# A change to a kernel

A Trainium2 kernel in raw Bass. Each change is traced through the code before it is run; then its result is given, and at the end why.

## The inputs

From the reference program:

~~~python
kernel_name = 'mk_flamingo_gated_d1_seqx_r4_15d10f'
~~~

The reference program's inputs, by name, type and shape:

~~~text
x: float32 [8, 100, 1024]
ctx_4096: float32 [8, 361, 1024]
g_xattn: float32 [1]
g_ffn: float32 [1]
L0_xattn_Wq: float32 [1024, 4096]
L0_xattn_Wk: float32 [1024, 1024]
L0_xattn_Wv: float32 [1024, 1024]
L0_xattn_Wo: float32 [4096, 1024]
L0_xattn_q_norm_w: float32 [128]
L0_xattn_k_norm_w: float32 [128]
L0_ffn_router_w: float32 [8, 1024]
L0_ffn_router_b: float32 [8]
L0_ffn_A: float32 [8, 16, 1024]
L0_ffn_Bm: float32 [8, 1024, 16]
~~~

## The kernel

This version passes the check below. Parts that the changes do not touch are left out, as marked.

~~~python
from contextlib import ExitStack
import numpy as np
import concourse.bass as bass
from concourse import mybir
F32 = mybir.dt.float32
F32R = mybir.dt.float32r
U32 = mybir.dt.uint32
ACT = mybir.ActivationFunctionType
ALU = mybir.AluOpType
AX = mybir.AxisListType
P = 128
B = 8
NQ = 100
# ... lines 14 to 19 left out
H = 32
G = 8
R = H // G
# ... lines 23 to 27 left out
QW = R * NQ
KW = GH * HD
TB = B // 2
# ... lines 31 to 43 left out
P1, P2, P6, P5, P7, P3, P4 = range(7)
# ... lines 45 to 89 left out
W_PLAIN = (P1, P2, P4, P3)
W_SUMS = (P6, P5, P7, P4)
W_RANK = {o: n for n, o in enumerate(W_SUMS)}
_q, _p = POS[NT, Q[0]], POS[NT - 1, P1]
# ... lines 94 to 97 left out
W_LOAD = {(NT - 3, P5): 0, (NT - 3, P3): 1, (NT - 2, P5): 2, (NT - 2, P3): 3}
X0 = 2
UNITS = G * B
AHEAD = 9
QB = 2 * R
LAST_Q = UNITS - AHEAD
OUT0 = LAST_Q
PARTS = 7
GQ = G // 2
CHUNKS = ([(P1, c) for c in range(GQ)] + [(P7, c) for c in range(GQ)] + [(o, c) for c in range(GQ) for o in (P5, P6)] +
# ... lines 108 to 120 stand in the diff
for _t in range(B // 2):
    for _i, _a in enumerate((0, 2, 3, 4, 5)):
        FFN_AT.setdefault(4 * _t + _a, []).append((_i, _t))
def cols(t):
    return min(P, ROWS_M - t * P)
def build(nc, x, ctxT, Wq, Wkv, Wo, AR, BmT, vecs, rows, out):
    with ExitStack() as ctx:
        def sem(name):
            return ctx.enter_context(nc.semaphore(name))
        def sb(name, shape, dt=F32):
            return ctx.enter_context(nc.sbuf_tensor(name, shape, dt))
        xnT_d = nc.dram_tensor("xnT_d", [P, C, B * NQ], F32).ap()
        xh_d = nc.dram_tensor("xh_d", [P, 2, TB, C, NQ], F32).ap()
        xl_d = nc.dram_tensor("xl_d", [P, 2, TB, C, NQ], F32).ap()
        kT_d = nc.dram_tensor("kT_d", [P, G, 2, 2 * ROWS_M], F32).ap()
        v_d = nc.dram_tensor("v_d", [2 * ROWS_M, G, 2, HD], F32).ap()
# ... lines 137 to 142 stand in the diff
        wqk = sb("wqk", [P, 1])
        rowc = sb("rowc", [P, 2 + 2 * E])
        gates_t = sb("gates_t", [P, 2])
        cffn = sb("cffn", [P, 1])
        rq = sb("rq", [P, G, B * R])
# ... lines 148 to 151 left out
        ms = sb("ms", [P, B * R])
# ... lines 153 to 162 left out
        def at(name, offset, shape, dt=F32):
            return nc.alloc_sbuf_tensor_at(name, shape, dt, offset=base + offset)
        KB = 1024
        HI, LO, AOP = 0, 56 * KB, 112 * KB
        RAW = AOP + 16 * KB
        TMP = RAW + 16 * KB
# ... lines 169 to 186 left out
        sq = at("sq", HI + 51200, [P, 2, TW])
        xT_lo = at("xT_lo", LO, [P, 2, TB, C, NQ], F32R)
        pr = at("pr", LO + 25600, [P, 2, R, NK])
        pT_hi = at("pT_hi", LO + 40352, [P, KT, QW], F32R)
        pT_lo = at("pT_lo", LO + 46752, [P, KT, QW], F32R)
        ao = at("ao", LO + 53152, [P, 2, QW])
        q_hi = at("q_hi", AOP, [P, 2, QW], F32R)
        q_lo = at("q_lo", AOP + 3200, [P, 2, QW], F32R)
# ... lines 195 to 200 left out
        wo_raw = at("wo_raw", TMP, [P, 2, R, 512])
        at_hi = at("at_hi", HI, [P, 2, TB, QW], F32R)
        at_lo = at("at_lo", HI + 12800, [P, 2, TB, QW], F32R)
        oT_late = at("oT_late", HI + 25600, [P, C, TW])
# ... lines 205 to 215 stand in the diff
        xr = at("xr", RAW, [P, 2, D])
        ar = at("ar", AOP, [P, C, AE])
        bm = at("bm", AOP + 6400, [P, D])
        SM = TMP + 22 * KB + 512
# ... lines 220 to 293 left out
        q_done = sem("q_done")
# ... lines 295 to 298 left out
        rq_done = sem("rq_done")
# ... lines 300 to 303 left out
        q_lo_done = sem("q_lo_done")
# ... lines 305 to 315 left out
        ao_stored = [sem("ao_stored0"), sem("ao_stored1")]
        wo_in = [sem("wo_in0"), sem("wo_in1")]
        wo_hi_done = sem("wo_hi_done")
        wo_lo_done = sem("wo_lo_done")
        wo_used = sem("wo_used")
        t_in = [sem("t_in0"), sem("t_in1")]
# ... lines 322 to 327 stand in the diff
        oT_dve = sem("oT_dve")
        ffn_in = sem("ffn_in")
        xr_in = [sem("xr_in0"), sem("xr_in1")]
        t1_done = sem("t1_done")
# ... lines 332 to 356 left out
        def a_src(i):
# ... lines 358 to 363 left out
            return {P1: raw[:, 0, 0:KC, 0:n], P2: raw[:, 0, KC:C, 0:n], P4: raw[:, 1, KC:C, 0:n],
                    P6: st[:, 1, :, 0:n], P5: st[:, 0, :, 0:n], P7: st[:, 2, :, 0:n], P3: st[:, 1, :, 0:n]}[o]
        def t_src(n):
            return wr[:, (0, 3, 2, 1)[n]]
        def combined(engine, sums, copies, k):
            if k in PLAIN:
                engine.wait_ge(copies, PLAIN.index(k) + 1)
            else:
                engine.wait_ge(sums, winograd_steps(k))
        def bank_of(j):
# ... lines 374 to 376 left out
            return BK if o == P2 else CK if o in (P5, P3) else CHAIN[k % 2]
        def rows_at(k, m):
            return m * ROWS_M + k % NT * P
        def stored(u):
            return 16 * (u // 2 + 1)
        def out_bank(t):
# ... lines 383 to 392 stand in the diff
            return (t + TB) % B
        @block.sync
        def _(sp):
            def load_w(i):
# ... lines 397 to 400 left out
            def load_kv(k, m):
# ... lines 402 to 405 left out
                elif k > 2:
                    sp.wait_ge(a_lo_done, OIDX[k - 2, P4 if m else P2] + 1)
# ... lines 408 to 436 left out
            def store_x(b):
                sp.wait_ge(xt_lo_done, b + 1)
                th = b // TB
                s = x_stored[b % 2]
                sp.dma_start(xnT_d[:, :, b * NQ:(b + 1) * NQ], xTr[:, b % 2]).then_inc(s, 16)
                sp.dma_start(xh_d[:, th, b % TB], xTh[:, b % 2].bitcast(F32)).then_inc(s, 16)
                sp.dma_start(xl_d[:, th, b % TB], xTl[:, b % 2].bitcast(F32)).then_inc(s, 16)
# ... lines 444 to 495 left out
            def load_kT(u):
                g, b = u // B, u % B
                if u >= 2:
                    sp.wait_ge(s_done, 4 * (u - 2) + 4)
                r0 = b // TB * ROWS_M + b % TB * NC
                l0 = b // TB * ROWS_M + CTX_M + b % TB * NQ
                src = kT_d[:, g]
                sp.dma_start(kT[:, u % 2, :, 0:NC].bitcast(F32), src[:, :, r0:r0 + NC]).then_inc(kT_in[u % 2], 16)
                sp.dma_start(kT[:, u % 2, :, NC:NK].bitcast(F32), src[:, :, l0:l0 + NQ]).then_inc(kT_in[u % 2], 16)
            def load_vv(u):
# ... lines 506 to 510 left out
                dst = vv[:, u % 2].bitcast(F32)
                sp.dma_start(dst[0:ROWS[0], 0], v_d[r0:r0 + ROWS[0], g]).then_inc(vv_in[u % 2], 16)
                sp.dma_start(dst[0:ROWS[1], 1:3], v_d[r0 + OFF[1]:r0 + NC, g].rearrange("(t r) l d -> r t l d", t=2)
                             ).then_inc(vv_in[u % 2], 16)
                sp.dma_start(dst[0:NQ, 3], v_d[l0:l0 + NQ, g]).then_inc(vv_in[u % 2], 16)
# ... lines 516 to 554 stand in the diff
                sp.dma_start(tb[:, n % 2], Wo.rearrange("n (k c) p r d -> c r p (n k) d", k=2)[n // R, n % R]).then_inc(t_in[n % 2], 16)
            def store_t(n):
                sp.wait_ge(t_sum, 4 * n + 4)
                sp.dma_start(wt_d.rearrange("t c p r d -> c r p t d")[n // R, n % R], tb[:, n % 2]).then_inc(t_stored[n % 2], 16)
            for m in range(2):
                store_k(STEPS - 1, m)
            sp.wait_ge(k_stored, 16 * 2 * STEPS)
            for m in range(2):
                sp.wait_ge(v_stored[m], 16 * STEPS)
            load_kT(0)
# ... lines 565 to 612 stand in the diff
                    load_res(0)
                    load_res(1)
            def next_res(t):
                sp.wait_ge(x1_done, 2 * t + 2)
                load_res(t + 2)
            next_res(0)
            load_chunk(FIRST_OF[P3])
            load_chunk(FIRST_OF[P3] + 1)
            next_res(1)
            load_chunk(FIRST_OF[P3] + 2)
            store(0)
            load_chunk(FIRST_OF[P3] + 3)
# ... lines 625 to 637 left out
        def _(pool):
            pool.memset(ident[:], 0.0).then_inc(pool_consts, 1)
            pool.memset(mhalf[:], -0.5).then_inc(pool_consts, 1)
# ... lines 641 to 644 left out
            def sums(k):
# ... lines 646 to 650 left out
                if last:
                    pool.wait_ge(a_lo_done, OIDX[last, P5] + 1)
                pool.tensor_tensor(st[:, 0, :, 0:n], raw[:, 1, 0:KC], raw[:, 1, KC:C], ALU.add).then_inc(s_sum, 1)
                if last:
                    pool.wait_ge(a_lo_done, OIDX[last, P7] + 1)
                pool.tensor_tensor(st[:, 2, :, 0:n], raw[:, 0, 0:KC], raw[:, 1, 0:KC], ALU.subtract).then_inc(s_sum, 1)
            def second_sum(k):
                n = cols(k % NT)
                last = winograd_before(k)
                if last:
                    pool.wait_ge(a_lo_done, OIDX[last, P3] + 1)
                pool.wait_ge(s_sum, 4 * winograd_steps(k) - 3)
                pool.tensor_tensor(st[:, 1, :, 0:n], st[:, 0, :, 0:n], kvr[:, k % 2, 0, 0:KC, 0:n], ALU.subtract).then_inc(s_sum, 1)
            def last_sum(k):
                n = cols(k % NT)
                pool.wait_ge(a_lo_done, OIDX[k, P6] + 1)
                pool.tensor_tensor(st[:, 1, :, 0:n], kvr[:, k % 2, 0, KC:C, 0:n], st[:, 1, :, 0:n],
                                   ALU.subtract).then_inc(s_sum, 1)
            def key_rms(k, m):
                v, n = 2 * k + m, cols(k % NT)
                pool.wait_ge(ssk_done, v + 1)
                pool.tensor_tensor(msk[0:n, m], ssk[0:n, m], epst[0:n], ALU.add).then_inc(msk_done, 1)
# ... lines 673 to 675 left out
                pool.tensor_tensor(rk[0:n, m], msk[0:n, m], mhalf[0:n, 0:GH], ALU.pow).then_inc(rk_done, 1)
            def latent_rstd(b):
                pool.wait_ge(aggr_done, b + 1)
                pool.tensor_scalar(rstd[0:NQ, b, 0:1], mv[0:NQ, b, 1:2], 1.0, LN_EPS, ALU.mult, ALU.add).then_inc(var_done, 1)
                pool.wait_ge(var_done, b + 1)
                pool.tensor_tensor(rstd[0:NQ, b, 1:2], rstd[0:NQ, b, 0:1], mhalf[0:NQ, 0:1], ALU.pow).then_inc(rstd_done, 1)
            def at_product(j):
# ... lines 683 to 693 left out
                if o == P1 and k - 1 not in PLAIN:
                    second_sum(k)
                if o == P2:
                    last_sum(k)
                if o == P5 and k + 1 < STEPS and k + 1 not in PLAIN:
                    sums(k + 1)
                if o == P2 and 0 <= k - 1 - X0 < B:
                    latent_rstd(k - 1 - X0)
            for j in range(PRODUCTS + 3):
                at_product(j)
# ... lines 704 to 710 stand in the diff
                pool.tensor_scalar(pr[0:NQ, u % 2, i], pr[0:NQ, u % 2, i], rr[0:NQ, i:i + 1], None,
                                   ALU.mult).then_inc(p_done, 1)
            def weight_sum(i):
                n = i // 4
                to, a, b, minus = WT_OPS[i % 4]
                if i % 4 == 0:
                    pool.wait_ge(t_in[n % 2], 16 * (n // 2 + 1))
                elif i % 4 < 3:
# ... lines 719 to 750 stand in the diff
            pool.wait_ge(oT_act, 6)
            pool.tensor_tensor(oT_late[:, first], oT_late[:, first], oT_early[:, second], ALU.add).then_inc(mix_done, 1)
            pool.tensor_tensor(oT_early[:, second], oT_early[:, second], oT_late[:, second], ALU.add).then_inc(mix_done, 1)
            pool.wait_ge(mix_done, 2)
            pool.tensor_tensor(oT_late[:, second], oT_late[:, second], oT_late[:, first], ALU.add).then_inc(mix_done, 1)
            for t in range(B):
                if t == 2:
                    chunk_sums(FIRST_OF[P3])
                    chunk_sums(FIRST_OF[P3] + 1)
                    pool.wait_ge(oT_act, 8)
                    pool.tensor_tensor(oT_early[:, 2:4], oT_early[:, 2:4], c_tmp[:], ALU.add).then_inc(mix_done, 1)
                if t == 3:
                    chunk_sums(FIRST_OF[P3] + 2)
                    chunk_sums(FIRST_OF[P3] + 3)
                pool.wait_ge(ag2_done, t + 1)
                pool.tensor_scalar(mv2[0:NQ, t, 0:1], mv[0:NQ, t, 1:2], 1.0, LN_EPS, ALU.mult, ALU.add).then_inc(va2_done, 1)
                pool.wait_ge(va2_done, t + 1)
                pool.tensor_tensor(mv2[0:NQ, t, 1:2], mv2[0:NQ, t, 0:1], mhalf[0:NQ, 0:1], ALU.pow).then_inc(rs2_done, 1)
        @block.tensor
        def _(pe):
# ... lines 771 to 841 left out
            def query_part(n, c):
                h, th = n // 2, n % 2
                if c == 0:
                    pe.wait_ge(wq_lo_done, h + 1)
                    if h == 0:
                        pe.wait_ge(xT_in[th], 32)
# ... lines 848 to 853 left out
                if c == C - 1:
                    mm.then_inc(q_done, 1)
            def squares(n):
                g, i, th = n // QB, n // 2 % R, n % 2
# ... lines 858 to 877 left out
            def scores(u, i):
                a = 4 * u + i
                if i == 0:
                    pe.wait_ge(kT_in[u % 2], 32 * (u // 2 + 1))
                    pe.wait_ge(q_lo_done, u + 1)
# ... lines 883 to 912 left out
            def chunk_head(m, i, half=None):
                k = m % 2
                o, c = CHUNKS[m]
                if m < G:
                    pe.wait_ge(wo_lo_done, 8 * m + 2 * i + 2)
                elif i == 0:
                    pe.wait_ge(wo_lo_done, split_after(m))
                if i == c == 0 and half != 1:
                    if o == P1:
                        pe.wait_ge(ms_done, 2 * G)
                        pe.wait_ge(pT_lo_done, 4 * OUT0)
                    if o == P5:
                        pe.wait_ge(pT_lo_done, 4 * UNITS)
                        pe.wait_ge(exp_done, 4 * UNITS)
# ... lines 927 to 991 left out
            def last_slot(u):
                def x_(j):
                    part = PARTS * (u - OUT0 - 1) + j
                    chunk_head(part // 2 // R, part // 2 % R, part % 2)
# ... lines 996 to 1091 left out
        def _(act):
# ... lines 1093 to 1103 left out
            def plain_hi(h, n):
                o = W_PLAIN[n]
                if h == n == 0:
                    act.wait_ge(wr_first, 16)
                    act.activation(w_hi[:, o, 0:2], wr[:, 0, 0:2], ACT.Copy).then_inc(w_first[0], 1)
                    operand_hi(0)
                    act.wait_ge(wr_in[0], 16)
                    act.activation(w_hi[:, o, 2:KC], wr[:, 0, 2:KC], ACT.Copy).then_inc(w_plain_hi, 1)
# ... lines 1112 to 1115 left out
                act.activation(w_hi[:, o], wr[:, n], ACT.Copy).then_inc(w_plain_hi, 1)
            def weight_hi(h, n):
# ... lines 1118 to 1123 left out
                act.activation(w_hi[:, o], t_src(n), ACT.Copy).then_inc(w_hi_done, 1)
            def square_keys(k, m):
# ... lines 1126 to 1129 left out
                else:
                    act.wait_ge(prod_done, POS[k, Q[3] if k in PLAIN else P4] + 1)
# ... lines 1132 to 1144 left out
            def values_hi(k, m):
# ... lines 1146 to 1152 left out
                act.activation(vst[0:n, m, :, 0], cb[0:n, 1 + m].rearrange("p (g d) -> p g d", g=GH), ACT.Copy).then_inc(v_hi_done, 1)
            def copy_plain(k, i, o, bank, done):
# ... lines 1155 to 1160 left out
                act.activation(cb[:, i], ps[bank][:, 0:KW], ACT.Copy).then_inc(done, 1)
            def keep_p1(k):
                n = cols(k % NT)
                act.wait_ge(prod_done, POS[k, P1] + 1)
                if k >= 1:
                    act.wait_ge(kn_done, 2 * (k - 1) + 1)
                act.activation(cb[0:n, 0], ps[CHAIN[k % 2]][0:n, 0:KW], ACT.Copy).then_inc(p1_done, 1)
            def keep_u2(k):
                n = cols(k % NT)
                act.wait_ge(prod_done, POS[k, P6] + 1)
                if k >= 1:
                    act.wait_ge(v_lo_done, 2 * (k - 1) + 2)
                act.activation(cb[0:n, 1], ps[CHAIN[k % 2]][0:n, 0:KW], ACT.Copy).then_inc(u2_done, 1)
            def keep_u3(k):
                n = cols(k % NT)
                act.wait_ge(prod_done, POS[k, P7] + 1)
                if k >= 1:
                    act.wait_ge(v_lo_done, 2 * (k - 1) + 1)
                act.activation(cb[0:n, 2], ps[CHAIN[k % 2]][0:n, 0:KW], ACT.Copy).then_inc(u3_done, 1)
# ... lines 1180 to 1187 left out
            def latents_hi(b):
                act.wait_ge(xt_raw_done, b + 1)
                act.activation(xTh[:, b % 2], xTr[:, b % 2], ACT.Copy).then_inc(xt_hi_done, 1)
            def wq_split(h):
                act.wait_ge(wq_in[h % 2], 16 * (h // 2 + 1))
                if h >= 2:
                    act.wait_ge(q_done, 2 * (h - 2) + 2)
                act.activation(wq_hi[:, h % 2], wq_raw[:, h % 2], ACT.Copy).then_inc(wq_hi_done, 1)
            def load_xT(th):
                act.dma_start(xT_hi[:, th].bitcast(F32), xh_d[:, th]).then_inc(xT_in[th], 16)
                act.dma_start(xT_lo[:, th].bitcast(F32), xl_d[:, th]).then_inc(xT_in[th], 16)
# ... lines 1199 to 1203 left out
            def at_product(j):
# ... lines 1205 to 1244 left out
                if (k, o) == (STEPS - 1, P6):
                    act.wait_ge(prod_done, POS[STEPS - 1, P2] + 1)
# ... lines 1247 to 1249 left out
                if (k, o) == (STEPS - 1, P7):
                    act.wait_ge(prod_done, POS[STEPS - 1, P5] + 1)
# ... lines 1252 to 1254 left out
            def query_squares(n):
                act.wait_ge(q_done, n + 1)
# ... lines 1257 to 1262 left out
            def q_split(u):
# ... lines 1264 to 1267 left out
                act.activation(q_hi[:, u % 2], q_raw[:, u // B % 2, b], ACT.Copy).then_inc(q_hi_done, 1)
# ... lines 1269 to 1274 left out
            def p_split(u, t):
                act.wait_ge(pt_done, 4 * u + t + 1)
                act.activation(pT_hi[0:ROWS[t], t], ps[ptbank(u, t)][0:ROWS[t], 0:QW], ACT.Copy).then_inc(pT_hi_done, 1)
            def exps(u, i):
# ... lines 1279 to 1284 left out
                act.activation(pr[0:NQ, u % 2, i], ps[BS[i % 2]][0:NQ, 0:NK], ACT.Exp, bias=nm[0:NQ, i:i + 1],
                               scale=rq[0:NQ, g, R * b + i:R * b + i + 1], accum_out=rs[0:NQ, i:i + 1]).then_inc(exp_done, 1)
            def keep_attn(u):
                act.wait_ge(pv_done, u + 1)
                if u >= 2:
                    act.wait_ge(ao_stored[u % 2], stored(u - 2))
                act.activation(ao[:, u % 2], ps[BPV][:, 0:QW], ACT.Copy).then_inc(ao_done, 1)
# ... lines 1292 to 1314 stand in the diff
                    if o == P2:
                        to = c_tmp[:, n - 2]
                    else:
                        to = {P1: oT_early, P7: oT_late, P5: oT_late}[o][:, n + 4 * (o == P5)]
                    act.activation(to, ps[n + 4 * (o in UPPER)][:, 0:TW], ACT.Copy).then_inc(oT_act, 1)
            def slot(u):
                n = u + AHEAD - 1
                prev = u >= 1
                if n < 2 * H:
# ... lines 1324 to 1358 left out
            def last_slot(u):
                m = u - OUT0
                def x_(i):
                    if m < G:
                        chunk_piece(m, i)
# ... lines 1364 to 1366 left out
                if u + 1 < UNITS:
                    q_split(u + 1)
                x_(0)
                p_split(u - 1, 1)
# ... lines 1371 to 1379 stand in the diff
                keep_attn(u - 1)
            for u in range(OUT0):
                slot(u)
            bare_slot(OUT0)
            for u in range(OUT0 + 1, UNITS):
                last_slot(u)
            for t in range(KT):
                p_split(UNITS - 1, t)
                if t == 0:
                    chunk_weights(G)
                if t == 2:
                    chunk_heads(G)
            def turned_y(t):
# ... lines 1393 to 1395 left out
                for n in range(2):
                    act.activation(yT[:, t % 2, 4 * n:4 * n + 4].rearrange("p c q -> p (c q)"), ps[experts_bank(t) + n][:, 0:4 * NQ],
                                   ACT.Copy).then_inc(yT_done, 1)
# ... lines 1399 to 1403 left out
            def turned_h(t):
# ... lines 1405 to 1407 left out
                act.activation(hwT[:], ps[experts_bank(t) + 1][:, 0:NQ], ACT.Copy).then_inc(hwT_done, 1)
            keep_attn(UNITS - 1)
            accumulators(P7)
            for m in range(G + 1, TAIL0 + 1):
                if m == LAST_OF[P5] + 2:
                    accumulators(P5)
                chunk_weights(m)
# ... lines 1415 to 1420 stand in the diff
                    if i == 2:
# ... lines 1422 to 1429 stand in the diff
            turned_h(TB - 1)
            a, b, c, d = range(TB, B)
            for do, t in ((turned_y, a), (exps2, a), (turned_y, b), (turned_h, a), (turned_y, c), (exps2, b),
# ... lines 1433 to 1435 left out
        def _(dve):
            dve.memset(ones[:], 1.0).then_inc(ones_done, 1)
            def operand_lo(i):
                n = cols(OPS[i][0] % NT)
                dve.wait_ge(a_hi_done, i + 1)
                dve.tensor_tensor(a_lo[:, i % RING, :, 0:n], a_src(i), a_hi[:, i % RING, :, 0:n],
                                  ALU.subtract).then_inc(a_lo_done, 1)
            def plain_lo(h, n):
                o = W_PLAIN[n]
                if h == n == 0:
                    dve.wait_ge(w_first[0], 1)
                    dve.tensor_tensor(w_lo[:, o, 0:2], wr[:, 0, 0:2], w_hi[:, o, 0:2], ALU.subtract).then_inc(w_first[1], 1)
                    operand_lo(0)
                    dve.wait_ge(w_plain_hi, 1)
                    dve.tensor_tensor(w_lo[:, o, 2:KC], wr[:, 0, 2:KC], w_hi[:, o, 2:KC], ALU.subtract).then_inc(w_plain, 1)
                    return
                dve.wait_ge(w_plain_hi, 4 * h + n + 1)
                dve.tensor_tensor(w_lo[:, o], wr[:, n], w_hi[:, o], ALU.subtract).then_inc(w_plain, 1)
            def weight_lo(h, n):
                dve.wait_ge(w_hi_done, 4 * h + n + 1)
                dve.tensor_tensor(w_lo[:, W_SUMS[n]], t_src(n), w_hi[:, W_SUMS[n]], ALU.subtract).then_inc(w_lo_done, 1)
            def weight_sum(h, n):
                to, x, y, op = ((2, 3, 2, ALU.subtract), (0, 2, 0, ALU.add), (1, 1, 0, ALU.subtract), (3, 3, 0, ALU.subtract))[n]
                dve.wait_ge(w_plain, 4 * h + 4)
                if n != T3:
                    dve.wait_ge(t_done, 4 * h + (1 if n == T2 else 2))
                dve.tensor_tensor(wr[:, to], wr[:, x], wr[:, y], op).then_inc(t_done, 1)
            def key_sums(k, m):
# ... lines 1464 to 1467 left out
                dve.tensor_reduce(ssk[0:n, m], kn[0:n, m].rearrange("p (g d) -> p g d", g=GH), AX.X, ALU.add).then_inc(ssk_done, 1)
# ... lines 1469 to 1476 left out
            def keys_lo(k, m):
                v, n = 2 * k + m, cols(k % NT)
                dve.wait_ge(kT_hi_done, v + 1)
                dve.scalar_tensor_tensor(out=kst[:, :, 1, 0:n], in0=ps[KTB[m]][:].rearrange("p (g r) -> p g r", g=GH)[:, :, 0:n],
                                         scalar=wqk[:], in1=kst[:, :, 0, 0:n], op0=ALU.mult,
                                         op1=ALU.subtract).then_inc(kT_lo_done, 1)
            def values_lo(k, m):
                v, n = 2 * k + 1 - m, cols(k % NT)
                dve.wait_ge(v_hi_done, v + 1)
                dve.tensor_tensor(vst[0:n, m, :, 1], cb[0:n, 1 + m].rearrange("p (g d) -> p g d", g=GH), vst[0:n, m, :, 0],
                                  ALU.subtract).then_inc(v_lo_done, 1)
            def add_bank(k, i, bank, done):
                n = cols(k % NT)
                return dve.tensor_tensor(cb[0:n, i], ps[bank][0:n, 0:KW], cb[0:n, i], ALU.add).then_inc(done, 1)
            def sum_c11(k):
                dve.wait_ge(prod_done, POS[k, P2] + 1)
# ... lines 1493 to 1497 left out
            def sum_c12(k):
                dve.wait_ge(prod_done, POS[k, P3] + 1)
# ... lines 1500 to 1507 left out
            def normalise_latents(b):
                dve.wait_ge(rstd_done, b + 1)
                dve.wait_ge(aggr_done, b + 1)
                dve.tensor_scalar(xa[0:NQ, b % 2], xa[0:NQ, b % 2], mv[0:NQ, b, 0:1], rstd[0:NQ, b, 1:2],
                                  ALU.subtract, ALU.mult).then_inc(xn_done, 1)
            def latents_lo(b):
                dve.wait_ge(xt_hi_done, b + 1)
                dve.tensor_tensor(xTl[:, b % 2], xTr[:, b % 2], xTh[:, b % 2], ALU.subtract).then_inc(xt_lo_done, 1)
            def wq_split(h):
                dve.wait_ge(wq_hi_done, h + 1)
                dve.tensor_tensor(wq_lo[:, h % 2], wq_raw[:, h % 2], wq_hi[:, h % 2], ALU.subtract).then_inc(wq_lo_done, 1)
# ... lines 1519 to 1523 left out
            def at_product(j):
                k, o = SEQ[min(j, PRODUCTS - 1)]
                def summed(name):
                    return (name, j) in WHEN and WHEN[name, j] not in PLAIN
# ... lines 1528 to 1570 left out
                if k == NT + 5 and o in (P2, P5):
                    wq_split(int(o == P5))
                if k == 2 and o == P7:
# ... lines 1574 to 1577 left out
            def copy_queries(n):
                g, i, th = n // QB, n // 2 % R, n % 2
                dve.wait_ge(sq_done, n + 1)
                if g >= 2:
                    dve.wait_ge(q_lo_done, B * (g - 2) + TB * th + TB)
                dve.tensor_copy(q_raw[:, g % 2, TB * th:TB * th + TB, i * NQ:(i + 1) * NQ],
                                ps[QBANK[n % 2]][:, 0:TW].rearrange("p (b q) -> p b q", b=TB)).then_inc(qc_done, 1)
            def mean_squares(n):
                g, th = n // QB, n % 2
                if n % QB < QB - 2:
# ... lines 1588 to 1594 stand in the diff
                                  1.0 / HD, RMS_EPS, ALU.mult, ALU.add).then_inc(ms_done, 1)
            def next_wq(n):
                if n % 2 == 1 and n // 2 + 2 < H:
                    wq_split(n // 2 + 2)
            def q_split(u):
                dve.wait_ge(q_hi_done, u + 1)
                dve.tensor_tensor(q_lo[:, u % 2], q_raw[:, u // B % 2, u % B], q_hi[:, u % 2], ALU.subtract).then_inc(q_lo_done, 1)
# ... lines 1602 to 1605 left out
            for n in range(AHEAD - 1):
# ... lines 1607 to 1612 left out
            mean_squares(AHEAD - 2)
            q_split(0)
            def p_split(u, t):
# ... lines 1616 to 1618 left out
                dve.tensor_tensor(pT_lo[0:ROWS[t], t], ps[ptbank(u, t)][0:ROWS[t], 0:QW],
                                  pT_hi[0:ROWS[t], t], ALU.subtract).then_inc(pT_lo_done, 1)
            def maxima(u, i):
                a, g, b = 4 * u + i, u // B, u % B
# ... lines 1623 to 1629 stand in the diff
                dve.scalar_tensor_tensor(out=nm[0:NQ, i:i + 1], in0=mx[0:NQ, i:i + 1], scalar=-1.0,
                                         in1=rq[0:NQ, g, R * b + i:R * b + i + 1], op0=ALU.mult,
                                         op1=ALU.mult).then_inc(nm_done, 1)
            def inverse(u, i):
# ... lines 1634 to 1638 left out
            def chunk_piece(m, i):
                k = m % 2
                dve.wait_ge(wo_hi_done, 8 * m + 2 * i + 1)
                dve.tensor_tensor(wo_lo[:, k, i], wo_raw[:, k, i], wo_hi[:, k, i], ALU.subtract).then_inc(wo_lo_done, 1)
                dve.wait_ge(wo_hi_done, 8 * m + 2 * i + 2)
                dve.tensor_tensor(at_lo[:, k, :, i * NQ:(i + 1) * NQ], at_raw[k][:, :, i * NQ:(i + 1) * NQ],
                                  at_hi[:, k, :, i * NQ:(i + 1) * NQ], ALU.subtract).then_inc(wo_lo_done, 1)
            def chunk_weights(m):
                dve.wait_ge(wo_hi_done, split_after(m) - 1)
# ... lines 1648 to 1654 stand in the diff
                if o == P6:
                    dve.wait_ge(oT_act, 2)
                if o in (P4, P3):
                    dve.wait_ge(mix_done, 3)
                for n in (0, 1) if o in (P1, P7, P5, P2) else range(4):
                    acc = ps[bank + n][:, 0:TW]
                    if o in (P1, P7, P5):
                        to = {P1: oT_early, P7: oT_late, P5: oT_late}[o][:, n + 4 * (o == P5)]
                        dve.tensor_copy(to, acc).then_inc(oT_dve, 1)
                        continue
                    to = oT_late[:, n] if o == P4 else oT_early[:, n] if o == P2 else oT_early[:, 4 + n]
                    dve.tensor_tensor(to, acc, oT_early[:, n] if o == P6 else to, ALU.add).then_inc(oT_dve, 1)
            def slot(u):
                n = u + AHEAD - 1
# ... lines 1669 to 1711 left out
            def last_slot(u):
                m = u - OUT0
                def x_(i):
                    if m < G:
                        chunk_piece(m, i)
# ... lines 1717 to 1721 left out
                if u + 1 < UNITS:
                    q_split(u + 1)
                x_(0)
                p_split(u - 1, 1)
                maxima(u, 2)
                inverse(u, 2)
# ... lines 1728 to 1736 stand in the diff
            for u in range(OUT0):
                slot(u)
            bare_slot(OUT0)
            for u in range(OUT0 + 1, UNITS):
                last_slot(u)
            for t in range(KT):
                p_split(UNITS - 1, t)
                if t == 0:
                    chunk_weights(G)
                if t == 2:
                    chunk_heads(G)
            def residual(t):
# ... lines 1749 to 1752 left out
                for n in range(2):
                    dve.scalar_tensor_tensor(out=x1[0:NQ, t % 4, n * 512:(n + 1) * 512], in0=ps[out_bank(t) + n][0:NQ, :],
                                             scalar=gates_t[0:NQ, 0:1], in1=xr[0:NQ, t % 2, n * 512:(n + 1) * 512],
                                             op0=ALU.mult, op1=ALU.add).then_inc(x1_done, 1)
# ... lines 1757 to 1761 left out
            def norm(t):
# ... lines 1763 to 1766 left out
                dve.tensor_scalar(y[0:NQ, t % 2], x1[0:NQ, t % 4], mv[0:NQ, t, 0:1], mv2[0:NQ, t, 1:2],
                                  ALU.subtract, ALU.mult).then_inc(y_done, 1)
            def route_top(t):
                dve.wait_ge(ae_done, t + 1)
                dve.tensor_tensor(lg[0:NQ], ps[experts_bank(t)][0:NQ, ER:AE], rowc[0:NQ, 2:2 + E], ALU.add).then_inc(lg_done, 1)
# ... lines 1772 to 1778 left out
            def route_gates(t):
                dve.wait_ge(ex_done, t + 1)
                dve.tensor_reduce(exs[0:NQ], ex[0:NQ], AX.X, ALU.add).then_inc(gate_step, 1)
# ... lines 1782 to 1792 left out
                dve.tensor_tensor(we[0:NQ], wa[0:NQ], wb[0:NQ], ALU.add).then_inc(wsum_done, 1)
# ... lines 1794 to 1803 left out
            def final(t):
# ... lines 1805 to 1809 left out
                for n in range(2):
                    dve.scalar_tensor_tensor(out=x2[0:NQ, t % 2, n * 512:(n + 1) * 512], in0=ps[experts_bank(t) + n][0:NQ, :],
                                             scalar=cffn[0:NQ], in1=x1[0:NQ, t % 4, n * 512:(n + 1) * 512],
                                             op0=ALU.mult, op1=ALU.add).then_inc(x2_done, 1)
# ... lines 1814 to 1873 left out
~~~

## The check

Each version is built for the chip and then run in the instruction-level simulator with its race detector on. The run must end, and the outputs must be finite and agree with the reference within bounds. A version can fail by a data race, a semaphore race, a deadlock, NaN or inf, wrong values, a read of memory that it has not written, or a refusal by the build. The simulator fills memory that was never written with NaN and refuses most reads of bytes that still belong to an earlier tile. The race detector takes semaphore waits and drains, with what follows from them, as order. Queue order serves between TensorE's matmuls and transposes, except in the row-tile case below; on another engine it does not order a compute instruction's write after an earlier compute instruction's read, whatever the distance. It also counts as data races, when nothing orders them, two engines on one PSUM bank and 32-partition quadrant, reads included; two matmuls from different row tiles of one tiling mode into one bank and quadrant; and two Pool instructions in which different Q7 cores both read or both write the same 16 partitions, the cores being counted from each operand's start partition. A wait on an engine's compute instruction covers its earlier compute instructions. Most reads of SBUF or PSUM bytes last written under another tensor's name are refused, padding included.

## Change 1, to the kernel above

~~~diff
--- before.py
+++ after.py
@@ -108,13 +108,18 @@
           [(o, c) for o in (P4, P2, P3) for c in range(GQ)])
 FIRST_OF = {o: CHUNKS.index((o, 0)) for o in range(7)}
 LAST_OF = {o: CHUNKS.index((o, GQ - 1)) for o in range(7)}
-A_OF = {P1: ((0, 0),), P7: ((0, 0), (1, 0)), P5: ((1, 0), (1, 1)), P6: ((0, 0),), P4: ((1, 1),), P2: ((0, 1),), P3: ((0, 1),)}
-LOADS = {P1: 2, P7: 3, P5: 3, P6: 2, P4: 2, P2: 2, P3: 3}
-SUMMED = (P7, P5, P6, P3)
+A_OF = {P1: ((0, 0),), P7: (), P5: ((1, 0), (1, 1)), P6: ((0, 0),), P4: ((1, 1),), P2: ((0, 1),), P3: ((0, 1),)}
+A_LOADS = {P1: 1, P7: 1, P5: 2, P6: 1, P4: 1, P2: 1, P3: 2}
+SUMMED = (P5, P6, P3)
 WT_OF = {P6: 0, P4: 1, P7: 2, P5: 3}
 WT_OPS = ((2, 3, 2, True), (0, 2, 0, False), (3, 3, 0, True), (1, 1, 0, True))
 WT_STEPS = GQ * R
-WT_FIRST = 3
+WT_AT = {}
+for _n in range(4 * WT_STEPS):
+    WT_AT.setdefault(max(-1, (_n - 4) * 6 // 7), []).append(_n)
+WT_DONE = {n: next(u for u in WT_AT if 4 * n + 3 in WT_AT[u]) for n in range(WT_STEPS)}
+S3_AT = 34
+S3_STEPS = GQ * TB
 UPPER = (P5, P4)
 TAIL0 = FIRST_OF[P2]
 FFN_AT = {}
@@ -137,6 +142,7 @@
         at_d = nc.dram_tensor("at_d", [G, B, P, QW], F32).ap()
         wt_d = nc.dram_tensor("wt_d", [4, GQ, P, R, 512], F32).ap()
         s2_d = nc.dram_tensor("s2_d", [GQ, P, TB, QW], F32).ap()
+        s3_d = nc.dram_tensor("s3_d", [GQ, P, TB, QW], F32).ap()
         ident = sb("ident", [P, P])
         mhalf = sb("mhalf", [P, B * R])
         qkw = sb("qkw", [P, 2])
@@ -205,11 +211,16 @@
         x1 = at("x1", HI + 38400, [P, 4, D])
         at_raw = (at("at_raw0", RAW + 8 * KB, [P, TB, QW]), at("at_raw1", TMP + 16 * KB, [P, TB, QW]))
         at_more = at("at_more", LO, [P, 2, TB, QW])
+        at_far = at("at_far", HI + 38400, [P, 2, TB, QW])
         oT_early = at("oT_early", LO + 12800, [P, C, TW])
         c_tmp = at("c_tmp", LO + 48640, [P, 2, TW])
         wo_hi = at("wo_hi", WR, [P, 2, R, 512], F32R)
         wo_lo = at("wo_lo", WR + 16 * KB, [P, 2, R, 512], F32R)
         oT = (oT_late, oT_early)
+        a21 = (at_raw[0][:], at_far[:, 0])
+        a22 = (at_more[:, 0], at_far[:, 1])
+        a11 = (at_raw[1][:], at_more[:, 1])
+        s3b = [(at_raw[n % 2][:, n // 2 * 2], at_raw[n % 2][:, n // 2 * 2 + 1]) for n in range(4)]
         y = at("y", LO + 25600, [P, 2, D])
         yT = at("yT", LO + 33792, [P, 2, C, NQ])
         x2 = at("x2", LO + 40192, [P, 2, D])
@@ -322,6 +333,10 @@
         t_sum = sem("t_sum")
         t_stored = [sem("t_stored0"), sem("t_stored1")]
         at_sum = sem("at_sum")
+        at_in = [sem("at_in0"), sem("at_in1")]
+        s3_in = [sem(f"s3_in{i}") for i in range(4)]
+        s3_sum = sem("s3_sum")
+        s3_stored = [sem(f"s3_stored{i}") for i in range(4)]
         s2_stored = sem("s2_stored")
         mix_done = sem("mix_done")
         oT_act = sem("oT_act")
@@ -383,10 +398,13 @@
             return 0 if t in (TB + 1, TB + 3) else 4
         def experts_bank(t):
             return (2, 6, 4, 0)[t - TB] if t >= TB else 6
+        def a_raw(m):
+            o, c = CHUNKS[m]
+            return a21[c % 2] if o == P5 else a11[c % 2] if o == P6 else at_raw[m % 2][:]
         def split_after(m):
             return 8 * (m + 1) if m < G else 8 * G + 2 * (m + 1 - G)
-        def out_loaded(m):
-            return 16 * sum(LOADS[CHUNKS[n][0]] for n in range(m % 2, m + 1, 2))
+        def a_loaded(m):
+            return 16 * sum(A_LOADS[CHUNKS[n][0]] for n in range(m % 2, m + 1, 2))
         def summed(m):
             return R * sum(o in SUMMED for o, c in CHUNKS[:m + 1])
         def batch_of(t):
@@ -516,39 +534,70 @@
             def store_attn(u):
                 sp.wait_ge(ao_done, u + 1)
                 sp.dma_start(at_d[u // B, u % B], ao[:, u % 2]).then_inc(ao_stored[u % 2], 16)
-            def load_chunk(m):
+            def load_weights(m):
                 o, c = CHUNKS[m]
-                k = m % 2
                 if m < 2:
-                    sp.wait_ge(t_stored[k], 16 * WT_STEPS // 2)
+                    sp.wait_ge(t_stored[m], 16 * WT_STEPS // 2)
                 else:
                     sp.wait_ge(wo_lo_done, split_after(m - 2))
-                if m == FIRST_OF[P7]:
-                    sp.wait_ge(q_done, 2 * H)
-                for th, gh in A_OF[o]:
-                    for i in range(2):
-                        sp.wait_ge(ao_stored[i], stored((GQ * gh + c) * B + th * TB + 2 + i))
                 if o in WT_OF:
                     w = wt_d[WT_OF[o], c]
                 else:
                     w = Wo[int(o == P3), c if o == P1 else GQ + c]
-                sp.dma_start(wo_raw[:, k], w).then_inc(wo_in[k], 16)
-                if m >= 2 and CHUNKS[m - 1][0] in SUMMED:
-                    sp.wait_ge(at_sum, summed(m - 1))
-                if m == LAST_OF[P6] + 2:
+                sp.dma_start(wo_raw[:, m % 2], w).then_inc(wo_in[m % 2], 16)
+            def load_heads_of(m):
+                o, c = CHUNKS[m]
+                k = m % 2
+                into = at_in[k]
+                for th, gh in A_OF[o]:
+                    for i in range(2):
+                        sp.wait_ge(ao_stored[i], stored((GQ * gh + c) * B + th * TB + 2 + i))
+                if m < 2:
+                    for i in range(4):
+                        sp.wait_ge(s3_stored[i], 16 * S3_STEPS // 4)
+                elif o in (P5, P6) and c >= 2 or m - 2 > LAST_OF[P6]:
+                    sp.wait_ge(wo_lo_done, split_after(m - (4 if o in (P5, P6) else 2)))
+                elif m - 2 <= LAST_OF[P7]:
+                    sp.wait_ge(wo_lo_done, split_after(m - 2))
+                if o == P5 and c == 0:
+                    sp.wait_ge(q_done, 2 * H)
+                if o == P5 and c == 1:
+                    sp.wait_ge(q_lo_done, UNITS)
+                if o == P5 and c >= 2:
+                    sp.wait_ge(at_sum, summed(m - 3))
+                if o == P6 and c >= 2:
+                    sp.wait_ge(s2_stored, 16 * (c - 1))
+                if o == P4 and c < 2:
+                    sp.wait_ge(at_sum, summed(LAST_OF[P6] - 2))
+                    sp.wait_ge(wo_lo_done, split_after(LAST_OF[P6] - 2))
+                    sp.wait_ge(s2_stored, 16 * (GQ - 1))
+                if o == P3 and c < 2:
                     sp.wait_ge(s2_stored, 16 * GQ)
-                dst = [at_raw[k][:], at_more[:, k]]
-                if o == P6:
-                    dst = dst[1:]
+                if o == P3 and c >= 2:
+                    sp.wait_ge(at_sum, summed(m - 2))
+                if o == P7:
+                    sp.dma_start(at_raw[k][:], s3_d[c]).then_inc(into, 16)
+                dst = {P5: (a21[c % 2], a22[c % 2]), P6: (a11[c % 2],)}.get(o, (at_raw[k][:],))
                 for (th, gh), to in zip(A_OF[o], dst):
-                    sp.dma_start(to, at_d[GQ * gh + c, TB * th:TB * th + TB].rearrange("b p q -> p b q")).then_inc(wo_in[k], 16)
+                    sp.dma_start(to, at_d[GQ * gh + c, TB * th:TB * th + TB].rearrange("b p q -> p b q")).then_inc(into, 16)
                 if o == P3:
-                    if c == 0:
-                        sp.wait_ge(s2_stored, 16 * GQ)
-                    sp.dma_start(at_more[:, k], s2_d[c]).then_inc(wo_in[k], 16)
+                    sp.dma_start(at_more[:, k], s2_d[c]).then_inc(into, 16)
+            def load_chunk(m):
+                load_weights(m)
+                load_heads_of(m)
+            def load_s3(n):
+                if n >= 4:
+                    sp.wait_ge(s3_stored[n % 4], 16 * (n // 4))
+                for th in range(2):
+                    u = n // TB * B + th * TB + n % TB
+                    sp.wait_ge(ao_stored[u % 2], stored(u))
+                    sp.dma_start(s3b[n % 4][th], at_d[u // B, u % B]).then_inc(s3_in[n % 4], 16)
+            def store_s3(n):
+                sp.wait_ge(s3_sum, n + 1)
+                sp.dma_start(s3_d[n // TB, :, n % TB], s3b[n % 4][0]).then_inc(s3_stored[n % 4], 16)
             def store_s2(c):
                 sp.wait_ge(at_sum, summed(FIRST_OF[P6] + 2 * c))
-                sp.dma_start(s2_d[c], at_raw[1][:]).then_inc(s2_stored, 16)
+                sp.dma_start(s2_d[c], a11[c % 2]).then_inc(s2_stored, 16)
             def load_t(n):
                 if n >= 2:
                     sp.wait_ge(t_stored[n % 2], 16 * (n // 2))
@@ -565,48 +614,55 @@
             load_vv(0)
             load_kT(1)
             load_vv(1)
-            load_t(0)
-            load_t(1)
             def load_heads(n):
                 h = n // 2 + 2
                 if n % 2 == 1 and 4 <= h < H:
                     load_wq(h)
             for n in range(AHEAD):
                 load_heads(n)
-                if n in (2, 4, 7):
-                    store_t((2, 4, 7).index(n))
-                if n in (3, 5, 8):
-                    load_t(2 + (3, 5, 8).index(n))
+                if n == AHEAD - 2:
+                    load_t(0)
+                    load_t(1)
             for u in range(UNITS):
                 load_heads(u + AHEAD)
+                if 1 <= u < UNITS - 1:
+                    load_kT(u + 1)
+                for n in range(WT_STEPS):
+                    if u == WT_DONE[n] + 1:
+                        store_t(n)
+                    if u == WT_DONE[n] + 2 and n + 2 < WT_STEPS:
+                        load_t(n + 2)
+                if 0 <= u - S3_AT - 2 < S3_STEPS:
+                    store_s3(u - S3_AT - 2)
+                if 0 <= u - S3_AT < S3_STEPS:
+                    load_s3(u - S3_AT)
+                if u in (OUT0 - 2, OUT0 - 1):
+                    load_chunk(u - OUT0 + 2)
                 if OUT0 + 1 <= u:
                     load_chunk(u - OUT0 + 1)
+                if u == UNITS - 1:
+                    load_heads_of(G + 2)
+                    load_heads_of(G + 3)
                 if u >= 1:
-                    if u + 1 < UNITS:
-                        load_kT(u + 1)
                     store_attn(u - 1)
                     if u + 1 < UNITS:
                         load_vv(u + 1)
-                n = u // 4 + WT_FIRST - 1
-                if u >= 4 and u % 4 == 0 and n < WT_STEPS:
-                    store_t(n)
-                if u >= 4 and u % 4 == 1 and n + 2 < WT_STEPS:
-                    load_t(n + 2)
-                if u in (OUT0 - 3, OUT0 - 2):
-                    load_chunk(u - OUT0 + 3)
-            store_s2(0)
-            load_chunk(G + 2)
+            load_weights(G + 2)
             store_attn(UNITS - 1)
+            load_weights(G + 3)
             def load_res(t):
                 sp.dma_start(xr[0:NQ, t % 2], x[batch_of(t)]).then_inc(xr_in[t % 2], 16)
             def store(t):
                 sp.wait_ge(x2_done, 2 * t + 2)
                 sp.dma_start(out[batch_of(t)], x2[0:NQ, t % 2]).then_inc(x2_stored[t % 2], 16)
-            for m in range(G + 3, FIRST_OF[P3]):
-                if CHUNKS[m - 1][0] == P6:
-                    store_s2(CHUNKS[m - 1][1])
-                load_chunk(m)
-                if m == FIRST_OF[P4]:
+            for m in range(G + 4, FIRST_OF[P3]):
+                if m % 2 == 0 and m <= LAST_OF[P6] + 1:
+                    store_s2((m - G - 4) // 2)
+                if m == LAST_OF[P6] + 2:
+                    store_s2(GQ - 1)
+                load_heads_of(m)
+                load_weights(m)
+                if m == FIRST_OF[P4] + 2:
                     sp.wait_ge(pv_done, UNITS)
                     sp.dma_start(ar[:], AR).then_inc(ffn_in, 16)
                     sp.dma_start(bm[:], BmT).then_inc(ffn_in, 16)
@@ -704,7 +760,8 @@
             def unit_rms(u):
                 g, b = u // B, u % B
                 pool.wait_ge(ms_done, 2 * g + b // TB + 1)
-                pool.tensor_tensor(rq[0:NQ, g, R * b:R * b + R], ms[0:NQ, R * b:R * b + R], mhalf[0:NQ, 0:R], ALU.pow).then_inc(rq_done, 1)
+                c = slice(R * b, R * (b + TB))
+                pool.tensor_tensor(rq[0:NQ, g, c], ms[0:NQ, c], mhalf[0:NQ, 0:R * TB], ALU.pow).then_inc(rq_done, 1)
             def scale(u, i):
                 a = 4 * u + i
                 pool.wait_ge(rr_done, a + 1)
@@ -719,32 +776,33 @@
                     pool.wait_ge(t_sum, i)
                 pool.tensor_tensor(tb[:, n % 2, to], tb[:, n % 2, a], tb[:, n % 2, b],
                                    ALU.subtract if minus else ALU.add).then_inc(t_sum, 1)
+            def early_sum(n):
+                pool.wait_ge(s3_in[n % 4], 32 * (n // 4 + 1))
+                pool.tensor_tensor(s3b[n % 4][0], s3b[n % 4][0], s3b[n % 4][1], ALU.subtract).then_inc(s3_sum, 1)
             def chunk_sums(m):
                 o, c = CHUNKS[m]
-                k = m % 2
-                pool.wait_ge(wo_in[k], out_loaded(m))
+                pool.wait_ge(at_in[m % 2], a_loaded(m))
                 if o == P6:
                     pool.wait_ge(at_sum, summed(m - 1))
-                    pool.wait_ge(wo_lo_done, split_after(m - 2))
-                    if c:
-                        pool.wait_ge(s2_stored, 16 * c)
-                for i in range(R):
-                    q = slice(i * NQ, (i + 1) * NQ)
-                    pool.tensor_tensor(at_raw[k][:, :, q], at_raw[0 if o == P6 else k][:, :, q], at_more[:, k, :, q],
-                                       ALU.add if o == P5 else ALU.subtract).then_inc(at_sum, 1)
-            for i in range(4 * WT_FIRST):
+                to, x, y = {P5: (a21[c % 2], a21[c % 2], a22[c % 2]), P6: (a11[c % 2], a21[c % 2], a11[c % 2]),
+                            P3: (at_raw[m % 2], at_raw[m % 2], at_more[:, m % 2])}[o]
+                for b in range(TB):
+                    pool.tensor_tensor(to[:, b], x[:, b], y[:, b], ALU.add if o == P5 else ALU.subtract).then_inc(at_sum, 1)
+            unit_rms(0)
+            for i in WT_AT[-1]:
                 weight_sum(i)
-            unit_rms(0)
             for u in range(UNITS):
-                if u + 1 < UNITS:
+                if u % TB == TB - 1 and u + 1 < UNITS:
                     unit_rms(u + 1)
                 for i in range(R):
                     scale(u, i)
-                if u + 4 * WT_FIRST < 4 * WT_STEPS:
-                    weight_sum(u + 4 * WT_FIRST)
-                if FIRST_OF[P7] <= u - OUT0 + 1 <= LAST_OF[P7]:
-                    chunk_sums(u - OUT0 + 1)
-            for m in range(FIRST_OF[P5], LAST_OF[P6] + 1):
+                for i in WT_AT.get(u, ()):
+                    weight_sum(i)
+                if 0 <= u - S3_AT - 1 < S3_STEPS:
+                    early_sum(u - S3_AT - 1)
+                if u == UNITS - 2:
+                    chunk_sums(FIRST_OF[P5])
+            for m in range(FIRST_OF[P6], LAST_OF[P6] + 1):
                 chunk_sums(m)
             first, second = (slice(0, C // 2), slice(C // 2, C))
             pool.wait_ge(oT_dve, 10)
@@ -1292,23 +1350,24 @@
             def chunk_piece(m, i):
                 k = m % 2
                 if i == 0:
-                    act.wait_ge(wo_in[k], out_loaded(m))
+                    act.wait_ge(wo_in[k], 16 * (m // 2 + 1))
+                    act.wait_ge(at_in[k], a_loaded(m))
                 if m >= 2:
                     act.wait_ge(wo_used, R * (m - 2) + i + 1)
                 act.activation(wo_hi[:, k, i], wo_raw[:, k, i], ACT.Copy).then_inc(wo_hi_done, 1)
-                if CHUNKS[m][0] in SUMMED:
-                    act.wait_ge(at_sum, summed(m - 1) + i + 1)
                 act.activation(at_hi[:, k, :, i * NQ:(i + 1) * NQ], at_raw[k][:, :, i * NQ:(i + 1) * NQ], ACT.Copy).then_inc(wo_hi_done, 1)
             def chunk_weights(m):
                 k = m % 2
-                act.wait_ge(wo_in[k], out_loaded(m))
+                act.wait_ge(wo_in[k], 16 * (m // 2 + 1))
                 if m >= 2:
                     act.wait_ge(wo_used, R * (m - 1))
                 act.activation(wo_hi[:, k], wo_raw[:, k], ACT.Copy).then_inc(wo_hi_done, 1)
             def chunk_heads(m):
                 if CHUNKS[m][0] in SUMMED:
                     act.wait_ge(at_sum, summed(m))
-                act.activation(at_hi[:, m % 2], at_raw[m % 2][:], ACT.Copy).then_inc(wo_hi_done, 1)
+                else:
+                    act.wait_ge(at_in[m % 2], a_loaded(m))
+                act.activation(at_hi[:, m % 2], a_raw(m), ACT.Copy).then_inc(wo_hi_done, 1)
             def accumulators(o):
                 act.wait_ge(wo_used, R * (LAST_OF[o] + 1))
                 for n in (2, 3):
@@ -1371,9 +1430,9 @@
                 exps(u, 2)
                 p_split(u - 1, 2)
                 exps(u, 3)
-                x_(1)
                 if PARTS * (u - OUT0 - 1) + 4 == 2 * R * FIRST_OF[P7]:
                     accumulators(P1)
+                x_(1)
                 p_split(u - 1, 3)
                 x_(2)
                 x_(3)
@@ -1415,6 +1474,8 @@
                 chunk_heads(m)
             for n in range(4 * GQ):
                 m = TAIL0 + n // 2 + 1
+                if n == 2 * GQ:
+                    accumulators(P2)
                 for i, t in sorted(FFN_AT.get(n - 1, ())):
                     if i == 1:
                         turned_y(t)
@@ -1422,8 +1483,6 @@
                         exps2(t)
                     if i == 3:
                         turned_h(t)
-                if n == 2 * GQ:
-                    accumulators(P2)
                 if m < len(CHUNKS):
                     (chunk_heads if n % 2 else chunk_weights)(m)
             exps2(TB - 1)
@@ -1588,7 +1647,7 @@
                     return
                 dve.wait_ge(ss_done, n + 1)
                 if g >= 1:
-                    dve.wait_ge(rq_done, B * (g - 1) + TB * th + TB)
+                    dve.wait_ge(rq_done, 2 * (g - 1) + th + 1)
                 c0, c1 = R * TB * th, R * TB * (th + 1)
                 dve.tensor_scalar(ms[0:NQ, c0:c1].rearrange("p (n o) -> p n o", o=1),
                                   ps[SS][0:NQ, 2 * c0:2 * c1].rearrange("p (n o) -> p n o", o=2)[:, :, 0:1],
@@ -1623,7 +1682,7 @@
                 dve.wait_ge(s_done, a + 1)
                 dve.tensor_reduce(mx[0:NQ, i:i + 1], ps[BS[i % 2]][0:NQ, 0:NK], AX.X, ALU.max).then_inc(mx_done, 1)
                 if i == 0:
-                    dve.wait_ge(rq_done, u + 1)
+                    dve.wait_ge(rq_done, u // TB + 1)
                 if a >= 4:
                     dve.wait_ge(exp_done, a - 3)
                 dve.wait_ge(mx_done, a + 1)
@@ -1648,7 +1707,7 @@
                 dve.tensor_tensor(wo_lo[:, m % 2], wo_raw[:, m % 2], wo_hi[:, m % 2], ALU.subtract).then_inc(wo_lo_done, 1)
             def chunk_heads(m):
                 dve.wait_ge(wo_hi_done, split_after(m))
-                dve.tensor_tensor(at_lo[:, m % 2], at_raw[m % 2][:], at_hi[:, m % 2], ALU.subtract).then_inc(wo_lo_done, 1)
+                dve.tensor_tensor(at_lo[:, m % 2], a_raw(m), at_hi[:, m % 2], ALU.subtract).then_inc(wo_lo_done, 1)
             def accumulators(o):
                 dve.wait_ge(wo_used, R * (LAST_OF[o] + 1))
                 bank = 4 * (o in UPPER)
@@ -1728,9 +1787,9 @@
                 maxima(u, 3)
                 p_split(u - 1, 2)
                 inverse(u, 3)
-                x_(1)
                 if PARTS * (u - OUT0 - 1) + 4 == 2 * R * FIRST_OF[P7]:
                     accumulators(P1)
+                x_(1)
                 p_split(u - 1, 3)
                 x_(2)
                 x_(3)
~~~

### Trace

1. Hunks in order.
 - Constants: `A_OF[P7]` becomes `()`. `A_LOADS` replaces `LOADS`, and `SUMMED` drops P7. `WT_AT`, `WT_DONE`, `S3_AT` = 34 and `S3_STEPS` = 16 are new.
 - Memory and semaphores: DRAM `s3_d`. SBUF `at_far` at HI+38400 (12800 bytes, under `x1`). Views `a21`, `a22`, `a11`, `s3b`. Semaphores `at_in[2]`, `s3_in[4]`, `s3_sum`, `s3_stored[4]`.
 - Helpers: `a_raw`, `a_loaded`.
 - SP: `load_chunk` split into weights (`wo_in`) and heads (`at_in`); `load_s3`/`store_s3`; t, kT and chunk loads moved.
 - Pool: `unit_rms` per half group, `early_sum`, new `chunk_sums` loops.
 - ACT and DVE: new waits, `a_raw`, `accumulators` moved, `rq_done` counts changed.

2. Chunk numbers: P1 0-3, P7 4-7, P5 8, 10, 12, 14, P6 9, 11, 13, 15, P4 16-19, P2 20-23, P3 24-27. UNITS = 64, OUT0 = 55.

3. Do the weight sums still meet their loads? `WT_AT`: i 0-3 at -1, i 4-5 at 0, i = 63 at 354//7 = 50. `WT_DONE` is -1 for n = 0, 2 for n = 1, 50 for n = 15. SP stores n = 0 at u = 0, after Pool's sums 0-3, which precede its unit loop. `load_t(2)` is issued at u = 1 and Pool uses it at u = 3. The last store is at u = 51, and chunk 0 loads at u = 53 behind `sp.wait_ge(t_stored[m], 16 * WT_STEPS // 2)`, 128 = 8 stores of that parity. This closes.

4. `unit_rms`: it writes 16 columns, `c = slice(R * b, R * (b + TB))`, for u = 0, 4, 8, ..., 60. `mhalf` has 32 columns and 16 are read. `maxima` waits `u // TB + 1`: u = 0 gives 1, u = 31 gives 8, u = 63 gives 16. `mean_squares` for g, th overwrites ms after `2 * (g - 1) + th + 1`, which is the rms of the same half one group earlier. `unit_rms(8)` at Pool u = 7 needs ms_done 3, as that call did before at the same place. No cycle shows.

5. s3 ring: `load_s3(n)` at u = 34+n, the sum at Pool u = 35+n, the store at u = 36+n. n = 0 reads units 0 and 4; n = 15 reads 27 and 31, each behind `ao_stored`. Slot reuse by load n (n >= 4) waits `s3_stored[n % 4]` at 16*(n//4), and `s3_in` is 32 per use. Each wait covers the one load in flight, since the next load follows the store, which follows the sum. Chunks 0 and 1 wait for 64 on all four `s3_stored`, covering both the reuse of `at_raw` and the later reads of `s3_d`. The difference th 0 minus th 1 is the one P7 took before. Operands are [P, QW] in SBUF from partition 0, legal for Pool. Who last used the bytes at RAW+8 KB around u = 34 stands in omitted lines.

6. `at_in[k]` for chunks 0-7: load m waits `wo_lo_done` at `split_after(m - 2)`. DVE's split of m-2 follows ACT's `act.wait_ge(at_in[k], a_loaded(m))` for m-2. So one load per semaphore is in flight, and the exact counts mean one thing only.

7. Does that hold from chunk 8 on? Load 8 (P5, c = 0) at SP u = 62: m-2 = 6 <= 7, so it waits split_after(6) = 56, then `q_done`, and issues two DMAs on `at_in[0]`. Before them the count is 64 (chunks 0, 2, 4, 6). The waiter is Pool's `chunk_sums(8)`: `pool.wait_ge(at_in[m % 2], a_loaded(m))`, a_loaded(8) = 16*(1+1+1+1+2) = 96.

8. Load 10 (P5, c = 1) is `load_heads_of(G + 2)` at u = 63. Its branches: m < 2 no; `c >= 2 or m - 2 > LAST_OF[P6]` is 1 >= 2 or 8 > 15, no; `m - 2 <= LAST_OF[P7]` is 8 <= 7, no. What remains is `ao_stored` for units 14, 15, 46 and 47, and `sp.wait_ge(q_lo_done, UNITS)`. It then adds two more DMAs on `at_in[0]`. Is there another wait on SP between loads 8 and 10 that proves 8 landed?
 - `store_attn(61)` needs keep_attn(61), which stands in ACT's `last_slot(62)`; the printed ACT and DVE work there handles chunk 7, and `chunk_piece` waits `at_in[1]`.
 - `load_weights(9)` and `load_heads_of(9)` wait split_after(7) = 64, the pieces of chunk 7 from DVE `last_slot(62)`.
 - `q_lo_done` 64 comes from DVE `q_split(63)` at the head of `last_slot(62)`.
 - On Pool, `chunk_sums(8)` comes after all of `scale(62, i)`. Slot 62 needs p_split(61), hence scale(61), which is earlier in Pool's queue. Work that needs scale(63) belongs to unit 63's tail and is not waited for here.
 So nothing before load 10 depends on the wait for 96.

9. Does issue from one queue help? The Trainium skill's DMA page says completion is not FIFO per issuing engine, and warns that two in-flight DMAs sharing a semaphore can fill each other's count. Here 64 + one DMA of load 8 + one DMA of load 10 = 96: Pool may start summing `a21[0]` and `a22[0]` with the other half of load 8 still outstanding. The wait can be met by different increments, so the suspicion stands.

10. The other parity: load 9 (P6, c = 0) issues one DMA on `at_in[1]`, count 64 to 80. `load_heads_of(G + 3)`, m = 11, has c = 1 and 9 <= 7 false, so only old `ao_stored` waits remain, and it follows at once. `chunk_sums(9)` waits a_loaded(9) = 80, which load 11 alone could meet. The same fault, a second time.

11. Load 12: `split_after(8)` and `at_sum` at summed(9) = 8 prove loads 8 and 9 consumed, not load 10. So loads 10 and 12 overlap on `at_in[0]` against the wait for 128. The buffers alternate (`a21[c % 2]`), which is what allows two loads in flight, but the semaphore does not alternate with them.

12. Remaining places. `accumulators(P1)` moves ahead of `x_(1)` at u = 60: it needs chunk 3 (parts 24-31), whose pieces were split at slot 58, while `x_(1)` there splits chunk 5, so no cycle. `accumulators(P2)` at n = 8 waits wo_used 96, chunk 23; chunks 24 and 25 are already split by then, and only the FFN calls move after it. `at_far` is first written behind q_lo_done 64; `x1` reuses it later in the FFN. SP in the tail: `store_s2(0)` needs chunk_sums(9), whose load is already issued, so no deadlock is visible.

13. Weighing: the shared `at_in` counters break on the order alone, whatever the timing, at chunks 8/10, 9/11 and 10/12. The earliest is Pool's wait for 96 on `at_in[0]`. Early reading of `at_raw[0]` or `at_more` would be its consequence, so a semaphore race is the form expected first. Doubt remains only over omitted PE waits that might order load 8 before load 10. The forecast is a failure by semaphore race.

Verdict before the run: it fails with a semaphore race (chance of passing: 12 in 100).

### Result

The version failed with a semaphore race.

~~~text
SemaphoreRace: SP (I-1473) increments semaphore 204:at_in0 from 96 to 112 and is not ordered after Pool (I-2950)'s wait for it >= 96, which can be met by SP (I-1454) (incremented it to 80), SP (I-1455) (incremented it to 96) and also by SP (I-1455) (incremented it to 96) and this update: on hardware the wait may pass after either.
~~~

## Trying a fix

Steps 8 and 9 found it: Pool's wait for 96 on `at_in0` is load 8's, and I-1473 is load 10's first DMA. Steps 10 and 11 add 9/11 and 10/12; 15/17 shares it. SP must see load m-2 landed before issuing load m.

~~~diff
--- before.py
+++ after.py
@@ -550,4 +550,6 @@
                 k = m % 2
                 into = at_in[k]
+                if m >= 2:
+                    sp.wait_ge(at_in[k], a_loaded(m - 2))
                 for th, gh in A_OF[o]:
                     for i in range(2):
~~~

Every head load now follows the full count of the previous load of its parity, so its increments are ordered after those that any earlier wait counted. The awaited DMAs are already issued and need nothing further from SP, so no deadlock should arise. No semaphore is added and both buffer pairs stay. The remaining risk is a data race hidden by the first fault, most likely over `at_far`, whose earlier owner stands in left-out lines. Chance of passing: 77 in 100.

The patched version passed the check.

The run confirms that the wait closes 8/10; it tests no pair alone, and the patched version was not run on a chip. "SP must see load m-2 landed" is too strong: separate semaphores for the alternating buffers would also do. The cause omits 12/14, which the wait covers. It is wrong to add 15/17: at m = 17 SP calls `store_s2(GQ - 1)` before `load_heads_of(17)`, and its wait for `at_sum` at `summed(15)` is met only after Pool's wait for load 15, so load 17 was already ordered. It adds more order than needed: same-parity head loads no longer overlap, and SP's later work queues behind the wait.

## Why change 1 failed

The next increment of a semaphore that counts DMAs has to be ordered after the wait, or after the increments that the wait counted. In the earlier kernel heads shared `wo_in` with the weights, and every load from m = 2 first waited `split_after(m - 2)`, so chunk m-2 was already consumed. The Trainium skill's DMA page reports stale data on trn2 when DMAs in flight share a semaphore, so a chip is exposed.

The trace in hindsight. The forecast before the first run was right. Steps 7 to 9 decided it: 64 before load 8, a wait for 96, and no branch ordering load 10 after that wait.

Step 12 is false in "chunks 24 and 25 are already split by then". On ACT, n = 0 to 7 reaches m = 24; chunk 25 is split at n = 8 and 9, after `accumulators(P2)`. The verdict did not rest on it.

The result settles step 13's doubt about omitted PE waits for 8/10. The pairs 9/11 and 10/12 of steps 10 and 11 are not named in the message and were not run alone; in the patched version SP waits for the first load of each pair before issuing the second. Step 5 left the earlier use of RAW+8 KB to omitted lines.

To carry over. When a load is allowed to run two chunks further ahead by alternating its buffers, check that its semaphore alternates as deeply; if it does not, the next DMA on it must be ordered after the wait for the previous count, or after the increments which that wait counted.
